# A change to a kernel

A Trainium2 kernel in raw Bass. Each change is traced through the code before it is run; then its result is given, and at the end why.

## The inputs

From the reference program:

~~~python
kernel_name = 'mk_macaron_d1_jaxref_r8_ea3c8a'
_drawn_inputs = setup_inputs
def setup_inputs(seed: int=0):
    np.random.seed(seed)
    _w = jnp.asarray
    def _L0_attn_setup():
        import jax, jax.numpy as jnp
        import numpy as np
        B, S, D_MODEL = (2, 256, 128)
        NUM_HEADS, ATTN_DIM = (16, 64)
        key = jax.random.key(seed)
        ks = jax.random.split(key, 9)
        scale = 1.0 / np.sqrt(D_MODEL)
        states = jax.random.normal(ks[0], (B, S, D_MODEL), dtype=jnp.float32)
        Wq = jax.random.normal(ks[1], (D_MODEL, NUM_HEADS * ATTN_DIM), dtype=jnp.float32) * scale
        bq = jnp.zeros((NUM_HEADS * ATTN_DIM,), dtype=jnp.float32)
        Wk = jax.random.normal(ks[2], (D_MODEL, NUM_HEADS * ATTN_DIM), dtype=jnp.float32) * scale
        bk = jnp.zeros((NUM_HEADS * ATTN_DIM,), dtype=jnp.float32)
        Wv = jax.random.normal(ks[3], (D_MODEL, NUM_HEADS * ATTN_DIM), dtype=jnp.float32) * scale
        bv = jnp.zeros((NUM_HEADS * ATTN_DIM,), dtype=jnp.float32)
        Wo = jax.random.normal(ks[4], (NUM_HEADS * ATTN_DIM, D_MODEL), dtype=jnp.float32) * scale
        bo = jnp.zeros((D_MODEL,), dtype=jnp.float32)
        return {'states': states, 'Wq': Wq, 'bq': bq, 'Wk': Wk, 'bk': bk, 'Wv': Wv, 'bv': bv, 'Wo': Wo, 'bo': bo}
    _L0_attn_in = _L0_attn_setup()
    def _L0_ffn_setup():
        import jax, jax.numpy as jnp
        import numpy as np
        B, S, D = (4, 256, 128)
        E = 8
        DFF = 512
        CAP_FACTOR = 1.25
        key = jax.random.key(seed)
        ks = jax.random.split(key, 4)
        std_gate = float(np.sqrt(0.1 / D))
        inputs = jax.random.normal(ks[0], (B, S, D), dtype=jnp.float32)
        gate_w = jax.random.normal(ks[1], (E, D), dtype=jnp.float32) * std_gate
        w1 = jax.random.normal(ks[2], (E, D, DFF), dtype=jnp.float32) * (1.0 / np.sqrt(D))
        b1 = jnp.zeros((E, DFF), dtype=jnp.float32)
        w2 = jax.random.normal(ks[3], (E, DFF, D), dtype=jnp.float32) * (1.0 / np.sqrt(DFF))
        b2 = jnp.zeros((E, D), dtype=jnp.float32)
        return {'inputs': inputs, 'gate_w': gate_w, 'w1': w1, 'b1': b1, 'w2': w2, 'b2': b2}
    _L0_ffn_in = _L0_ffn_setup()
    _d = {'L0_attn_states': _L0_attn_in['states'], 'L0_attn_Wq': _L0_attn_in['Wq'], 'L0_attn_bq': _L0_attn_in['bq'], 'L0_attn_Wk': _L0_attn_in['Wk'], 'L0_attn_bk': _L0_attn_in['bk'], 'L0_attn_Wv': _L0_attn_in['Wv'], 'L0_attn_bv': _L0_attn_in['bv'], 'L0_attn_Wo': _L0_attn_in['Wo'], 'L0_attn_bo': _L0_attn_in['bo'], 'L0_ffn_gate_w': _L0_ffn_in['gate_w'], 'L0_ffn_w1': _L0_ffn_in['w1'], 'L0_ffn_b1': _L0_ffn_in['b1'], 'L0_ffn_w2': _L0_ffn_in['w2'], 'L0_ffn_b2': _L0_ffn_in['b2']}
    _x0 = _d['L0_attn_states']
    _d['L0_attn_states'] = jax.random.normal(jax.random.fold_in(jax.random.key(seed), 1), (4, 512, 128), dtype=_x0.dtype)
    del _x0
    return _d
def setup_inputs(seed=0):
    import zlib
    import numpy as np
    out = dict(_drawn_inputs(seed))
    spreads = {'L0_attn_bq': (0.0, 0.685),
     'L0_attn_bk': (0.0, 0.8),
     'L0_attn_bv': (0.0, 0.1),
     'L0_attn_bo': (0.0, 0.1),
     'L0_ffn_b1': (0.0, 0.509),
     'L0_ffn_b2': (0.0, 0.385)}
    factors = {}
    for name, (base, spread) in spreads.items():
        noise = np.random.default_rng([zlib.crc32(name.encode()), seed]).standard_normal(out[name].shape)
        drawn = base * np.exp(spread * noise) if base else spread * noise
        out[name] = jnp.asarray(drawn.astype(out[name].dtype))
    for name, factor in factors.items():
        out[name] = (out[name] * factor).astype(out[name].dtype)
    return out
~~~

## The kernel

This version passes the check below. Parts that the changes do not touch are left out, as marked.

~~~python
from contextlib import ExitStack
import numpy as np
import concourse.bass as bass
from concourse import mybir
F32 = mybir.dt.float32
F16 = mybir.dt.float16
BF16 = mybir.dt.bfloat16
U32 = mybir.dt.uint32
ALU = mybir.AluOpType
ACT = mybir.ActivationFunctionType
X_AXIS = mybir.AxisListType.X
ABSMAX = bass.bass_isa.ReduceOp.max
P = 128
NTOK = 2048
NT = 16
GT = 4
NG = NT // GT
GN = GT * P
FIRST = ((0, 4), (4, 4), (8, 8))
NS = len(FIRST)
ROW = P + 1
E = 8
CAP = 320
SLOTS = E * CAP
DFF = 512
FT = DFF // P
NPAIR = 8
HD = 64
EPS = 1e-5
NEG = -30000.0
LN_PSHIFT = float(np.log(16.0))
ROUTE_STEPS = 13
KOFF = [0, 512, 1024, 896]
CHUNKS = [(0, 512, [0]), (512, 512, [1, 3]), (1024, 256, [2])]
ORDER = [(c, h) for c in range(3) for h in range(2)]
POOL_LOWS = [(0, 0), (0, 1), (2, 0), (2, 1)]
V_LOWS = [(1, 0), (1, 1)]
X_STATS, X_APPLY, X_TURN = {0: 2, 1: 3}, {0: 1, 1: 2, 2: 3}, {1: 1, 2: 2, 3: 3}
B1_COL, BQ_COL, BK_COL, BO_COL, GW_COL, ROWS = 0, 32, 40, 48, 49, 57
class Steps:
    def __init__(self, eng, sem, base, total):
        self.eng, self.sem, self.base, self.total, self.k = eng, sem, base, total, 0
    def done(self, ins):
        self.k += 1
        ins.then_inc(self.sem, 1)
        self.eng.wait_ge(self.sem, self.base + self.k)
    def end(self):
        assert self.k == self.total, (self.k, self.total)
def macaron(nc, x_d, wq, bq, wk, bk, wv, bv, wo, bo, gate_w, w1, b1, w2, b2, out):
    ctx = ExitStack()
    with ctx:
        def sb(name, shape, dt):
            return ctx.enter_context(nc.sbuf_tensor(name, shape, dt))
        def bank(name):
            return ctx.enter_context(nc.psum_tensor(name, [P, 512], F32))
        def sem(name):
            return ctx.enter_context(nc.semaphore(name))
        disp = [nc.dram_tensor(f"disp{k}", [SLOTS + NTOK, ROW], F32, kind="Internal").ap() for k in range(2)]
        ytok = [nc.dram_tensor(f"ytok{k}", [NTOK + SLOTS, P], F32, kind="Internal").ap() for k in range(2)]
# ... lines 60 to 62 left out
        X = sb("X", [P, NT, P], F32)
        XN = sb("XN", [P, NT, ROW], F32)
        xa = sb("xa", [P, GT, P], F32)
        G = sb("G", [P, NT, P], F32)
        xT = sb("xT", [P, NT * P], F32)
        XH = sb("XH", [P, NT * P], F16)
        XL = sb("XL", [P, NT * P], F16)
        Wf = sb("Wf", [P, 4096], F32)
        WH = sb("WH", [P, 4096], F16)
        WL = sb("WL", [P, 4096], F16)
# ... lines 73 to 76 left out
        RT = sb("RT", [P, ROWS], F32)
        empty = sb("empty", [P, SLOTS // P, ROW], F32)
        identf = sb("identf", [P, P], F32)
        identb = sb("identb", [P, P], BF16)
        onesb = sb("onesb", [P, P], BF16)
        lower = sb("lower", [P, P], BF16)
        maskn = sb("maskn", [P, P], BF16)
        pick = sb("pick", [P, E], F32)
# ... lines 85 to 116 left out
        wts = sb("wts", [P, NT], F32)
        idx = sb("idx", [P, NT], U32)
        XE = [sb(f"XE{u}", [P, 3, ROW], F32) for u in range(2)]
        nxt = [sb(f"nxt{u}", [P, 3], U32) for u in range(2)]
        who = [sb(f"who{u}", [P, 3], U32) for u in range(2)]
        W1 = [sb(f"W1_{u}", [P, DFF], F32) for u in range(2)]
        W2 = [sb(f"W2_{u}", [P, FT, P], F32) for u in range(2)]
        xeT = sb("xeT", [P, CAP], F32)
        hT = [sb(f"hT{u}", [P, FT, CAP], F32) for u in range(2)]
        Y = [sb(f"Y{u}", [P, 3, P], F32) for u in range(2)]
        am = sb("am", [P, 8], F32)
        Tq = [sb(f"Tq{u}", [P, GN], F32) for u in range(2)]
        Tk = [sb(f"Tk{u}", [P, GN], F32) for u in range(2)]
        Vh = [sb(f"Vh{u}", [P, GT, 2, HD + 1], F16) for u in range(2)]
        Vl = [sb(f"Vl{u}", [P, GT, 2, HD], F16) for u in range(2)]
        Pf = [[sb(f"Pf{h}", [P, 1280], F32) for h in range(2)], [Wf[:, 1280 * h:1280 * (h + 1)] for h in range(2)]]
        Tv = [sb("Tv", [P, GN], F32), Wf[:, 2560:2560 + GN]]
        Ph = [[sb(f"Ph{u}{h}", [P, 1280], F16) for h in range(2)] for u in range(2)]
        Pl = [[sb(f"Pl{u}{h}", [P, 1280], F16) for h in range(2)] for u in range(2)]
        bvr, bvt, bvu = Pf[0][0][:, 0:1024], Ph[0][0][:, 0:1024].bitcast(BF16), Ph[0][1][:, 0:1024].bitcast(BF16)
        rden = [sb(f"rden{h}", [P, GT], F32) for h in range(2)]
        cn = [sb(f"cn{u}", [P, GT, P], F32) for u in range(2)]
        CT = sb("CT", [P, NPAIR, GN], F32)
        yT = sb("yT", [P, GN], F32)
        sc = [bank(f"sc{i}") for i in range(4)]
        pj0, pj1, cx, tT = bank("pj0"), bank("pj1"), bank("cx"), bank("tT")
        hbank = sc
        names = """w_in rows_in b2_in bv_in slots_empty consts bvs_zero bv_zero pool_const rt_ps rt_ready
            carry0 stat_step scale_step var_ready rs_pow xn_ready xa_ready xa_ps xt_ps xt_ready
            logit_ps dl_ready el_ready mask_ready rank_ps rank_read route_step idx_ready scattered
            w1_in0 w1_in1 w2_in0 w2_in1 xe_in0 xe_in1 xe_ps xe_ready h_ps h_ready y_ps y_ready y_sc0 y_sc1
            kept combined passed amax amax_all wscale bv_ready w_split w_ready
            q_ps k_ps v_ps tq tk tv v_hi v_lo
            s_ps exp_done p_hi p_lo_v p_lo_p ctx_ps rden_ready ctxn ct_ps ct_ready wo_ps yt yt_ps x_added
            x_hi x_lo out_done""".split()
        S = {n: sem(n) for n in names}
        w1_in, w2_in = [S["w1_in0"], S["w1_in1"]], [S["w2_in0"], S["w2_in1"]]
        xe_in, y_sc = [S["xe_in0"], S["xe_in1"]], [S["y_sc0"], S["y_sc1"]]
        half = lambda h: slice(HD * h, HD * h + HD)
        gsem = [sem(f"gathered{g}") for g in range(NG)]
        x_in = [sem(f"x_in{k}") for k in range(NS)]
        block = ctx.enter_context(nc.Block())
        def low_part(s, h, c):
            done, lows = ("p_lo_p", POOL_LOWS) if (c, h) in POOL_LOWS else ("p_lo_v", V_LOWS)
            return S[done], len(lows) * s + lows.index((c, h)) + 1
        def score_bank(h, c):
            return sc[2 * h + (c == 1)]
        @block.sync
        def _(sp):
            def load_w1(e, u):
                sp.dma_start(W1[u][:], w1[bass.ds(e, 1), :, :].rearrange("a d f -> (a d) f")).then_inc(w1_in[u], 16)
            def load_w2(e, u):
                sp.dma_start(W2[u][:], w2[bass.ds(e, 1), :, :].rearrange("a (t p) d -> p (a t) d", p=P)).then_inc(w2_in[u], 16)
            def load_tokens(e, u, phase):
                d = disp[phase]
                sp.dma_start(XE[u][:, 0:2, :], d[bass.ds(e * CAP, 2 * P), :].rearrange("(p j) d -> p j d", j=2)).then_inc(xe_in[u], 16)
                sp.dma_start(XE[u][0:CAP - 2 * P, 2, :], d[bass.ds(e * CAP + 2 * P, CAP - 2 * P), :]).then_inc(xe_in[u], 16)
            def fill(phase):
                sp.dma_start(disp[phase][0:SLOTS, :].rearrange("(p j) d -> p j d", p=P), empty[:]).then_inc(S["slots_empty"], 16)
                sp.dma_start(ytok[phase][0:NTOK, :].rearrange("(p j) d -> p j d", p=P), empty[:, 0:NT, 0:P]).then_inc(S["slots_empty"], 16)
            for k, (t0, tiles) in enumerate(FIRST):
                sp.dma_start(X[:, t0:t0 + tiles, :], x_v[:, t0:t0 + tiles, :]).then_inc(x_in[k], 16)
            for phase in range(2):
                if phase:
                    sp.wait_ge(S["y_ps"], E)
                else:
                    sp.wait_ge(S["consts"], 2)
                    fill(0)
                for u in range(2):
                    load_w1(u, u)
                    load_w2(u, u)
                if phase:
                    fill(1)
                sp.wait_ge(S["scattered"], 16 * NT * (phase + 1))
                load_tokens(0, 0, phase)
                load_tokens(1, 1, phase)
                n0 = E * phase
                def first_layer(e, u):
                    sp.wait_ge(S["xe_ready"], n0 + e + 1)
                    load_tokens(e + 2, u, phase)
                    sp.wait_ge(S["h_ps"], FT * (n0 + e + 1))
                    load_w1(e + 2, u)
                def second_layer(e, u):
                    sp.wait_ge(S["y_ps"], n0 + e + 1)
                    load_w2(e + 2, u)
                first_layer(0, 0)
                with sp.Fori(0, E // 2 - 2) as ee:
                    first_layer(2 * ee + 1, 1)
                    second_layer(2 * ee, 0)
                    first_layer(2 * ee + 2, 0)
                    second_layer(2 * ee + 1, 1)
                first_layer(E - 3, 1)
                second_layer(E - 4, 0)
                second_layer(E - 3, 1)
                for u in range(2):
                    sp.wait_ge(y_sc[u], 48 * (E // 2) * (phase + 1))
                for g in range(NG):
                    sp.dma_start(G[:, GT * g:GT * g + GT, :], y_v[phase][:, GT * g:GT * g + GT, :]).then_inc(gsem[g], 16)
            with sp.Fori(0, NG) as g:
                sp.wait_ge(S["combined"], NG + 1 + g)
                sp.dma_start(out_v[:, bass.ds(GT * g, GT), :], X[:, bass.ds(GT * g, GT), :]).then_inc(S["out_done"], 16)
            sp.wait_ge(S["out_done"], 16 * NG)
        @block.gpsimd
        def _(pool):
            pool.memset(mhalf[:], -0.5)
            pool.memset(identf[:], 0.0).then_inc(S["pool_const"], 1)
            pool.memset(identb[:], 0.0).then_inc(S["pool_const"], 1)
            pool.memset(onesb[:], 1.0).then_inc(S["pool_const"], 1)
            pool.memset(maskn[:], 0.0).then_inc(S["pool_const"], 1)
            pool.memset(lower[:], 1.0).then_inc(S["pool_const"], 1)
            pool.wait_ge(S["pool_const"], 5)
            for m in (identf, identb):
                pool.affine_select(out=m[:], in_=m[:], compare_op=ALU.not_equal, fill=1.0, base=0,
                                   pattern=[[-1, P]], channel_multiplier=1)
            pool.affine_select(out=maskn[:], in_=maskn[:], compare_op=ALU.is_ge, fill=NEG, base=0,
                               pattern=[[1, P]], channel_multiplier=-1)
            pool.affine_select(out=lower[:], in_=lower[:], compare_op=ALU.is_ge, fill=0.0, base=0,
                               pattern=[[1, P]], channel_multiplier=-1)
            pool.iota(pick[:], [[-1, E]], base=E, channel_multiplier=0, allow_small_or_imprecise_dtypes=True)
            pool.iota(ebase[:], [[CAP, E]], base=-1, channel_multiplier=0, allow_small_or_imprecise_dtypes=True)
            pool.iota(tok[:], [[P, NT]], base=SLOTS, channel_multiplier=1, allow_small_or_imprecise_dtypes=True)
            pool.iota(number[:], [[P, NT]], base=0, channel_multiplier=1)
            pool.memset(pshift[:], LN_PSHIFT).then_inc(S["consts"], 1)
            pool.memset(empty[:], 0.0).then_inc(S["pool_const"], 1)
            pool.wait_ge(S["pool_const"], 6)
            pool.iota(empty[:, :, P:ROW].bitcast(U32), [[1, SLOTS // P], [1, 1]], base=NTOK,
                      channel_multiplier=SLOTS // P).then_inc(S["consts"], 1)
            def inv_std(n, k0, tiles):
                a = slice(k0, k0 + tiles)
                pool.wait_ge(S["var_ready"], n + 1)
                pool.tensor_tensor(r0[:, a], ve[:, a], mhalf[:, a], ALU.pow).then_inc(S["rs_pow"], 1)
            def dispatch(n, phase, k0, tiles):
                pool.wait_ge(S["idx_ready"], n + 1)
                pool.sem_inc(S["passed"], 1)
                for t in range(k0, k0 + tiles):
                    pool.indirect_dma_start(disp[phase], bass.IndirectOffsetOnAxis(ap=idx[:, t:t + 1], axis=0),
                                            XN[:, t, :], None).then_inc(S["scattered"], 16)
            def experts(phase):
                with pool.Fori(0, E // 2) as ee:
                    for u in range(2):
                        pool.wait_ge(S["y_ready"], E * phase + 2 * ee + u + 1)
                        pool.sem_inc(S["passed"], 1)
                        for j in range(3):
                            m = min(P, CAP - P * j)
                            pool.indirect_dma_start(ytok[phase], bass.IndirectOffsetOnAxis(ap=who[u][0:m, j:j + 1], axis=0),
                                                    Y[u][0:m, j, :], None).then_inc(y_sc[u], 16)
            for k, (t0, tiles) in enumerate(FIRST):
                inv_std(k, t0, tiles)
            pool.memset(bvf[:], 0.0).then_inc(S["bv_zero"], 1)
            pool.memset(bvs[:], 0.0).then_inc(S["bvs_zero"], 1)
            for u in range(2):
                pool.memset(Vh[u][:, :, :, HD:HD + 1], 1.0)
            pool.wait_ge(S["slots_empty"], 32)
            for k, (t0, tiles) in enumerate(FIRST):
                dispatch(k, 0, t0, tiles)
            pool.wait_ge(S["amax"], 1)
            pool.partition_all_reduce(am[:, 1:2], am[:, 0:1], P, ABSMAX).then_inc(S["amax_all"], 1)
            experts(0)
            def low(dst, src, hi, done):
                pool.tensor_tensor(dst, src, hi, ALU.subtract).then_inc(done, 1)
            def v_low(i, u):
                pool.wait_ge(S["v_hi"], i + 1)
                low(Vl[u][:], Tv[u][:].rearrange("p (t h d) -> p t h d", t=GT, h=2), Vh[u][:, :, :, 0:HD], S["v_lo"])
            def p_low(s, u):
                for c, h in POOL_LOWS:
                    a, n, _ = CHUNKS[c]
                    pool.wait_ge(S["p_hi"], 6 * s + 2 * c + h + 1)
                    low(Pl[u][h][:, a:a + n], Pf[u][h][:, a:a + n], Ph[u][h][:, a:a + n], S["p_lo_p"])
            def step(b, r, score=True, between=None):
                i, u = NPAIR * b + r, r % 2
                if between:
                    between()
                if score:
                    p_low(i - 1, 1 - u)
                    v_low(i - 1, 1 - u)
            def batch_inv_std(b):
                inv_std(NS + NG + b, 0, GT)
            def batch_dispatch(b):
                dispatch(NS + b, 1, 0, GT)
            inv_std(NS, 0, GT)
            inv_std(NS + 1, 0, GT)
            for r in range(NPAIR):
                step(0, r, score=r > 0)
                if r in X_STATS:
                    inv_std(NS + X_STATS[r], 0, GT)
            pool.wait_ge(S["slots_empty"], 64)
            for r in range(NPAIR):
                step(1, r)
                if r == 4:
                    batch_inv_std(0)
            for b in range(2, NG):
                for r in range(NPAIR):
                    step(b, r, between=(lambda: batch_dispatch(b - 2)) if r == 3 else None)
                    if r == 4:
                        batch_inv_std(b - 1)
            step(NG, 0)
            batch_dispatch(NG - 2)
            batch_inv_std(NG - 1)
            batch_dispatch(NG - 1)
            experts(1)
        @block.scalar
        def _(act):
            act.sem_inc(S["yt"], 1)
            act.sem_inc(S["ct_ready"], 1)
            act.dma_start(rows[B1_COL:B1_COL + 32, :], b1.rearrange("e (t p) -> (e t) p", p=P)).then_inc(S["rows_in"], 16)
            act.dma_start(rows[BQ_COL:BQ_COL + 8, :], bq.rearrange("(r p) -> r p", p=P)).then_inc(S["rows_in"], 16)
            act.dma_start(rows[BK_COL:BK_COL + 8, :], bk.rearrange("(r p) -> r p", p=P)).then_inc(S["rows_in"], 16)
            act.dma_start(rows[BO_COL:BO_COL + 1, :], bo.rearrange("(r p) -> r p", p=P)).then_inc(S["rows_in"], 16)
            act.dma_start(rows[GW_COL:GW_COL + 8, :], gate_w).then_inc(S["rows_in"], 16)
            act.dma_start(b2bc[:], b2.rearrange("e d -> (e d)").partition_broadcast(P)).then_inc(S["b2_in"], 16)
            act.wait_ge(S["rt_ps"], 1)
            act.activation(RT[:], pj0[:, 0:ROWS], ACT.Copy).then_inc(S["rt_ready"], 1)
            for k, w in enumerate((wq, wk, wv)):
                act.dma_start(Wf[:, 1024 * k:1024 * (k + 1)], w).then_inc(S["w_in"], 16)
            act.dma_start(Wf[:, 3072:4096].rearrange("p (r d) -> p r d", d=P), wo.rearrange("(r p) d -> p r d", p=P)).then_inc(S["w_in"], 16)
            def experts(phase):
                with act.Fori(0, E // 2) as ee:
                    for u in range(2):
                        for ft in range(FT):
                            k = FT * (2 * ee + u) + ft
                            act.wait_ge(S["h_ps"], FT * E * phase + k + 1)
                            act.activation(hT[u][:, ft, :], hbank[ft][:, 0:CAP], ACT.Relu,
                                           bias=RT[:, bass.ds(B1_COL + k, 1)]).then_inc(S["h_ready"], 1)
            def copy_xt(n, g, ps):
                act.wait_ge(S["xt_ps"], n + 1)
                act.activation(xT[:, GN * g:GN * g + GN], ps[:], ACT.Copy).then_inc(S["xt_ready"], 1)
            def exp_logits(n, k0, tiles):
                act.wait_ge(S["dl_ready"], n + 1)
                act.activation(el[:, k0:k0 + tiles], dl[:, k0:k0 + tiles], ACT.Exp).then_inc(S["el_ready"], 1)
            def split_x(g):
                act.wait_ge(S["xa_ps"], g + 1)
                act.activation(XH[:, GN * g:GN * g + GN], tT[:], ACT.Copy).then_inc(S["x_hi"], 1)
# ... lines 349 to 362 left out
            def tanh_qk(i, r):
                u = r % 2
                act.wait_ge(S["q_ps"], i + 1)
                if not (isinstance(i, int) and i < 2):
                    act.wait_ge(S["s_ps"], 6 * (i - 1))
                act.activation(Tq[u][:], pj0[:], ACT.Tanh, bias=RT[:, BQ_COL + r:BQ_COL + r + 1], scale=unscale).then_inc(S["tq"], 1)
                act.wait_ge(S["k_ps"], i + 1)
                act.activation(Tk[u][:], pj1[:], ACT.Tanh, bias=RT[:, BK_COL + r:BK_COL + r + 1], scale=unscale).then_inc(S["tk"], 1)
            def tanh_v(i, u):
                act.wait_ge(S["v_ps"], i + 1)
                if not (isinstance(i, int) and i < 2):
                    act.wait_ge(S["v_lo"], i - 1)
                act.activation(Tv[u][:], pj0[:], ACT.Tanh, scale=unscale).then_inc(S["tv"], 1)
            def v_high(i, u):
                act.wait_ge(S["tv"], i + 1)
                if not (isinstance(i, int) and i < 2):
                    act.wait_ge(S["ctx_ps"], 2 * i - 2)
                act.activation(Vh[u][:, :, :, 0:HD], Tv[u][:].rearrange("p (t h d) -> p t h d", t=GT, h=2),
                               ACT.Copy).then_inc(S["v_hi"], 1)
            def exps(s, u, c):
                a, n, _ = CHUNKS[c]
                for h in range(2):
                    act.wait_ge(S["s_ps"], 6 * s + 2 * c + h + 1)
                    if not (isinstance(s, int) and s < 2):
                        act.wait_ge(*low_part(s - 2, h, c))
                    act.activation(Pf[u][h][:, a:a + n], score_bank(h, c)[:, 0:n], ACT.Exp, scale=0.125,
                                   bias=pshift[:]).then_inc(S["exp_done"], 1)
            def copy_ct(t, r):
                act.wait_ge(S["ct_ps"], t + 1)
                act.activation(CT[:, r, :], tT[:], ACT.Copy).then_inc(S["ct_ready"], 1)
            def out_tanh(b, ps):
                act.wait_ge(S["wo_ps"], b + 1)
                act.activation(yT[:], ps[:], ACT.Tanh, bias=RT[:, BO_COL:BO_COL + 1]).then_inc(S["yt"], 1)
            def step(b, r, project=True, score=True, turn=True, between=None):
                i, u = NPAIR * b + r, r % 2
                if project:
                    tanh_qk(i, r)
                if between:
                    between()
                if score:
                    exps(i - 1, 1 - u, 0)
                    exps(i - 1, 1 - u, 1)
                if project:
                    tanh_v(i, u)
                if score:
                    exps(i - 1, 1 - u, 2)
                if turn:
                    copy_ct(i - 3, (r - 3) % NPAIR)
                if score:
                    v_high(i - 1, 1 - u)
            for r in range(NPAIR):
                step(0, r, score=r > 0, turn=r > 2, between=(lambda: split_x(X_TURN[r])) if r in X_TURN else None)
            for b in range(1, NG):
                between = {3: lambda: out_tanh(b - 1, tT), 6: lambda: copy_xt(NG - 1 + b, 0, tT),
                           7: lambda: exp_logits(NS - 1 + b, 0, GT)}
                for r in range(NPAIR):
                    step(b, r, between=between.get(r))
            step(NG, 0, project=False)
            copy_ct(NPAIR * NG - 2, NPAIR - 2)
            copy_ct(NPAIR * NG - 1, NPAIR - 1)
            out_tanh(NG - 1, pj1)
            copy_xt(2 * NG - 1, 0, tT)
            exp_logits(NS - 1 + NG, 0, GT)
            experts(1)
        @block.tensor
        def _(pe):
            mm = nc.tensor.matmul
            def transpose_group(src, ps, done):
                for t in range(GT):
                    last = nc.tensor.transpose(ps[:, P * t:P * t + P], src[:, t, 0:P], identf[:])
                last.then_inc(done, 1)
            def logits(g, at, ps, done):
                for t in range(GT):
                    o = E * (GT * at + t)
                    last = mm(ps[:, o:o + E], xT[:, P * (GT * g + t):P * (GT * g + t) + P], RT[:, GW_COL:GW_COL + E],
                              start=True, stop=True)
                if done:
                    last.then_inc(S["logit_ps"], 1)
            def rank_tokens(n, k0, tiles, ps):
                pe.wait_ge(S["mask_ready"], n + 1)
                mm(ps[:, 0:tiles * E], lower[:], mask[:, k0:k0 + tiles, :].rearrange("p t e -> p (t e)"), start=True, stop=False)
                for t in range(tiles - 1):
                    mm(ps[:, E * (t + 1):tiles * E].rearrange("p (t e) -> p t e", e=E), onesb[:],
                       mask[:, k0 + t:k0 + t + 1, :].broadcast_to([P, tiles - 1 - t, E]), start=False, stop=t == tiles - 2)
                for t in range(tiles):
                    last = mm(ps[:, tiles * E:(tiles + 1) * E], onesb[:], mask[:, k0 + t, :], start=t == 0, stop=t == tiles - 1)
                last.then_inc(S["rank_ps"], 1)
            def experts(phase):
                def tokens(n, u, cnt):
                    pe.wait_ge(xe_in[u], 32 * (cnt + 1))
                    nc.tensor.transpose(tT[:, 0:P], XE[u][:, 0, 0:P], identf[:])
                    nc.tensor.transpose(tT[:, P:2 * P], XE[u][:, 1, 0:P], identf[:])
                    m = CAP - 2 * P
                    nc.tensor.transpose(tT[:, 2 * P:CAP], XE[u][0:m, 2, 0:P], identf[0:m, 0:m]).then_inc(S["xe_ps"], 1)
                def hidden(n, u, cnt, first=False):
                    pe.wait_ge(w1_in[u], 16 * (cnt + 1))
                    pe.wait_ge(S["xe_ready"], n + 1)
                    for ft in range(FT):
                        if not first:
                            pe.wait_ge(S["h_ready"], FT * (n - 1) + ft + 1)
                        mm(hbank[ft][:, 0:CAP], W1[u][:, P * ft:P * ft + P], xeT[:], start=True, stop=True).then_inc(S["h_ps"], 1)
                def outputs(n, u, cnt):
                    pe.wait_ge(w2_in[u], 16 * (cnt + 1))
                    ybank = (pj0, pj1)[u]
                    for j, m in enumerate((P, P, CAP - 2 * P)):
                        for ft in range(FT):
                            if j == 0:
                                pe.wait_ge(S["h_ready"], FT * n + ft + 1)
                            last = mm(ybank[0:m, P * j:P * j + P], hT[u][:, ft, P * j:P * j + m], W2[u][:, ft, :],
                                      start=ft == 0, stop=ft == FT - 1)
                    last.then_inc(S["y_ps"], 1)
                n0, c0 = E * phase, E // 2 * phase
                tokens(n0, 0, c0)
                hidden(n0, 0, c0, first=True)
                tokens(n0 + 1, 1, c0)
                with pe.Fori(0, E // 2 - 1) as ee:
                    for u in range(2):
                        n = n0 + 2 * ee + u
                        hidden(n + 1, 1 - u, c0 + ee + u)
                        tokens(n + 2, u, c0 + ee + 1)
                        outputs(n, u, c0 + ee)
                hidden(n0 + E - 1, 1, c0 + E // 2 - 1)
                outputs(n0 + E - 2, 0, c0 + E // 2 - 1)
                pe.wait_ge(S["y_ready"], n0 + E - 2)
                outputs(n0 + E - 1, 1, c0 + E // 2 - 1)
            pe.wait_ge(S["consts"], 1)
            pe.wait_ge(S["rows_in"], 80)
            nc.tensor.transpose(pj0[:, 0:ROWS], rows[:], identf[0:ROWS, 0:ROWS]).then_inc(S["rt_ps"], 1)
            pe.wait_ge(S["rt_ready"], 1)
            lbank, rbank = (pj0, cx, sc[2]), (pj1, sc[3], tT)
            def turn_first(g):
                pe.wait_ge(S["xn_ready"], g + 1)
                if g >= 2:
                    pe.wait_ge(S["xt_ready"], g - 1)
                transpose_group(XN[:, GT * g:GT * g + GT], sc[g % 2], S["xt_ps"])
            def first_logits(g, k):
                t0, tiles = FIRST[k]
                pe.wait_ge(S["xt_ready"], g + 1)
                logits(g, g - t0 // GT, lbank[k], GT * (g + 1) == t0 + tiles)
            turn_first(0)
            first_logits(0, 0)
            turn_first(1)
            first_logits(1, 1)
            rank_tokens(0, *FIRST[0], rbank[0])
            turn_first(2)
            turn_first(3)
            first_logits(2, 2)
            rank_tokens(1, *FIRST[1], rbank[1])
            first_logits(3, 2)
            rank_tokens(2, *FIRST[2], rbank[2])
            experts(0)
            def norm_x(g):
                pe.wait_ge(S["xa_ready"], g + 1)
                if g:
                    pe.wait_ge(S["x_lo"], g)
                transpose_group(xa, tT, S["xa_ps"])
            norm_x(0)
            def wpart(w, lowpart, r):
                return (WL if lowpart else WH)[:, 1024 * w + P * r:1024 * w + P * r + P]
            TERMS = ((0, 0), (1, 0), (0, 1))
            def qk(i, b, r):
                first = isinstance(i, int) and i == 0
                if r == 0:
                    pe.wait_ge(S["x_lo"], b + 1)
                if not first:
                    pe.wait_ge(S["tv"], i)
                for w, ps, done in ((0, pj0, "q_ps"), (1, pj1, "k_ps")):
                    if w and not first:
                        pe.wait_ge(S["tk"], i)
                    if w and r == 0 and not first:
                        pe.wait_ge(S["rank_read"], NS + b - 1)
                    for t, (wl, xl) in enumerate(TERMS):
                        last = mm(ps[:], wpart(w, wl, r), (XL if xl else XH)[:, bass.ds(GN * b, GN)],
                                  start=t == 0, stop=t == 2)
                    last.then_inc(S[done], 1)
            def v(i, b, r):
                pe.wait_ge(S["tq"], i + 1)
                for t in range(GT):
                    o = pj0[:, P * t:P * t + P]
                    for k, (wl, xl) in enumerate(TERMS):
                        mm(o, (XL if xl else XH)[:, bass.ds(GN * b + P * t, P)], wpart(2, wl, r), start=k == 0, stop=False)
                    last = mm(o, onesb[:], bvs[:, P * r:P * r + P], start=False, stop=True)
                last.then_inc(S["v_ps"], 1)
            def scores(s, u, c, bank_read=None):
                first = isinstance(s, int) and s == 0
                if c == 0:
                    pe.wait_ge(S["tq"], s + 1)
# ... lines 550 to 557 left out
                for kt in kts:
                    o, w = KOFF[kt] - a, GN - P * kt
                    for h in range(2):
                        mm(score_bank(h, c)[:, o:o + w], Tk[u][half(h), P * kt:P * kt + P], Tq[u][half(h), P * kt:GN],
                           start=kt == kts[0], stop=False)
                for h in range(2):
                    for kt in kts:
                        o = KOFF[kt] - a
                        last = mm(score_bank(h, c)[:, o:o + P], identb[:], maskn[:], start=False, stop=kt == kts[-1])
                    last.then_inc(S["s_ps"], 1)
            def context(c, u, h):
# ... lines 569 to 572 left out
                pe.wait_ge(*low_part(c, h, 1))
                if h or not (isinstance(c, int) and c == 0):
                    pe.wait_ge(S["ctxn"], 2 * c + h)
                for qt in range(GT):
                    o = (HD + 1) * qt
                    for kt in range(qt + 1):
                        a = KOFF[kt] + P * (qt - kt)
                        mm(cx[:, o:o + HD + 1], Ph[u][h][:, a:a + P], Vh[u][:, kt, h, :], start=kt == 0, stop=False)
                        mm(cx[:, o:o + HD], Ph[u][h][:, a:a + P], Vl[u][:, kt, h, :], start=False, stop=False)
                        last = mm(cx[:, o:o + HD + 1], Pl[u][h][:, a:a + P], Vh[u][:, kt, h, :], start=False, stop=kt == qt)
                last.then_inc(S["ctx_ps"], 1)
            def tt_free(t):
                pe.wait_ge(S["ct_ready"], t + 1)
            def context_t(t, u):
                pe.wait_ge(S["ctxn"], 2 * t + 2)
                tt_free(t)
                transpose_group(cn[u], tT, S["ct_ps"])
            def project_out(b, ps, first=0, end=NPAIR):
                tt_free(NPAIR * b + end)
                for r in range(first, end):
                    last = mm(ps[:], Wf[:, 3072 + P * r:3072 + P * r + P], CT[:, r, :], start=r == 0, stop=r == NPAIR - 1)
                if end == NPAIR:
                    last.then_inc(S["wo_ps"], 1)
            def turn_out(b):
                pe.wait_ge(S["yt"], b + 2)
                for t in range(GT):
                    last = nc.tensor.transpose(tT[:, P * t:P * t + P], yT[:, P * t:P * t + P], identf[:])
                last.then_inc(S["yt_ps"], 1)
            def turn_batch(b):
                pe.wait_ge(S["xn_ready"], NG + b + 1)
                transpose_group(XN, tT, S["xt_ps"])
            def route_logits(b, ps):
                pe.wait_ge(S["xt_ready"], NG + b + 1)
                logits(0, 0, ps, True)
            def rank_batch(b, ps):
                rank_tokens(NS + b, 0, GT, ps)
            def step(b, r, project=True, score=True, mix=True, turn=True, early=None, late=None, end=None,
                     c1_read=None, tt_read=None):
                i, u = NPAIR * b + r, r % 2
# ... lines 612 to 637 left out
                    end()
            pe.wait_ge(S["w_split"], E)
            pe.wait_ge(S["bv_ready"], 8)
            for r in range(NPAIR):
                turned = r in X_TURN
                step(0, r, score=r > 0, mix=r > 1, turn=r > 2, early=(lambda: norm_x(X_TURN[r])) if turned else None,
                     tt_read=(S["x_lo"], NG) if r == 3 else None)
            for b in range(1, NG):
                early = {3: lambda: project_out(b - 1, tT), 4: lambda: turn_out(b - 1), 6: lambda: turn_batch(b - 1)}
                tt_read = {3: (S["yt"], b + 1),
                           4: (S["x_added"], b),
                           6: (S["xt_ready"], NG + b)}
                late = {7: lambda: rank_batch(b - 1, pj1)}
                end = {6: lambda: route_logits(b - 1, sc[1])}
                c1_read = {7: (S["dl_ready"], NS + b)}
                for r in range(NPAIR):
                    step(b, r, early=early.get(r), late=late.get(r), end=end.get(r),
                         c1_read=c1_read.get(r), tt_read=tt_read.get(r))
            step(NG, 0, project=False)
            pairs = NPAIR * NG
            pe.wait_ge(S["rank_read"], NS + NG - 1)
            project_out(NG - 1, pj1, 0, 6)
            context_t(pairs - 2, 0)
            context(pairs - 1, 1, 0)
            context(pairs - 1, 1, 1)
            project_out(NG - 1, pj1, 6, 7)
            context_t(pairs - 1, 1)
            project_out(NG - 1, pj1, 7, 8)
            turn_out(NG - 1)
            pe.wait_ge(S["x_added"], NG)
            turn_batch(NG - 1)
            route_logits(NG - 1, sc[1])
            rank_batch(NG - 1, sc[3])
            experts(1)
        @block.vector
        def _(dve):
            cnt = {"ln": 0}
            def ln_stats(n, first_tile, k0, tiles):
                s = Steps(dve, S["stat_step"], 2 * n, 2)
                dve.memset(spare[:], 0.0)
                for t in range(tiles):
                    last = dve.bn_stats(st[:, k0 + t, :], X[:, bass.ds(first_tile + t, 1), :].rearrange("p a d -> p (a d)"))
                s.done(last)
                dve.memset(spare[:], 0.0)
                for t in range(k0, k0 + tiles):
                    last = dve.bn_aggr(mv[:, t, :], st[:, t, :])
                s.done(last)
                a = slice(k0, k0 + tiles)
                dve.tensor_scalar(ve[:, a], mv[:, a, 1], EPS, None, ALU.add).then_inc(S["var_ready"], 1)
                s.end()
            def ln_scale(n, k0, tiles):
                s = Steps(dve, S["scale_step"], 3 * n, 3)
                dve.wait_ge(S["rs_pow"], n + 1)
                a = slice(k0, k0 + tiles)
                s.done(dve.tensor_tensor(ra[:, a], r0[:, a], r0[:, a], ALU.mult))
                s.done(dve.scalar_tensor_tensor(rb[:, a], ra[:, a], -0.5, ve[:, a], ALU.mult, ALU.mult))
                s.done(dve.scalar_tensor_tensor(rstd[:, a], rb[:, a], 1.5, r0[:, a], ALU.add, ALU.mult))
                s.end()
            def ln_apply(dst, first_tile, k0, tiles, done):
                for t in range(tiles):
                    xt = X[:, bass.ds(first_tile + t, 1), :].rearrange("p a d -> p (a d)")
                    last = dve.tensor_scalar(dst[:, t, 0:P], xt, mv[:, k0 + t, 0:1], rstd[:, k0 + t:k0 + t + 1],
                                             ALU.subtract, ALU.mult)
                last.then_inc(done, 1)
            def choose(s, n, k0, tiles, ps):
                a = slice(k0, k0 + tiles)
                lg = ps[:, 0:tiles * E].rearrange("p (t e) -> p t e", e=E)
                wide = lambda v: v[:, a].unsqueeze(2).broadcast_to([P, tiles, E])
                dve.wait_ge(S["logit_ps"], n + 1)
                s.done(dve.tensor_reduce(mx[:, a], lg, X_AXIS, ALU.max))
                dve.tensor_tensor(dl[:, a], lg, wide(mx), ALU.subtract).then_inc(S["dl_ready"], 1)
                dve.wait_ge(S["dl_ready"], n + 1)
                s.done(dve.tensor_scalar(m0[:, a], dl[:, a], 0.0, None, ALU.is_equal))
                s.done(dve.tensor_tensor(ms[:, a], m0[:, a], pick[:].unsqueeze(1).broadcast_to([P, tiles, E]), ALU.mult))
                s.done(dve.tensor_reduce(m2[:, a], ms[:, a], X_AXIS, ALU.max))
                dve.tensor_tensor(mask[:, a], ms[:, a], wide(m2), ALU.is_equal).then_inc(S["mask_ready"], 1)
            def place(s, n, first_tile, k0, tiles, ps):
                a = slice(k0, k0 + tiles)
                every = lambda v: v[:].unsqueeze(1).broadcast_to([P, tiles, E])
                tiles_at = bass.ds(first_tile, tiles)
                dve.wait_ge(S["mask_ready"], n + 1)
                dve.tensor_tensor(bases[:, a], every(ebase), mask[:, a], ALU.mult)
                dve.wait_ge(S["rank_ps"], n + 1)
                s.done(dve.tensor_tensor(pos[:, a], ps[:, 0:tiles * E].rearrange("p (t e) -> p t e", e=E), every(carry), ALU.add))
                dve.tensor_reduce(base[:, a], bases[:, a], X_AXIS, ALU.add)
                dve.tensor_tensor(carry[:], carry[:], ps[:, tiles * E:(tiles + 1) * E], ALU.add).then_inc(S["rank_read"], 1)
                s.done(dve.tensor_tensor(ranks[:, a], pos[:, a], mask[:, a], ALU.mult))
                s.done(dve.tensor_reduce(rank[:, a], ranks[:, a], X_AXIS, ALU.add))
# ... lines 726 to 728 left out
                s.done(dve.tensor_tensor(sk[:, a], sd[:, a], keep[:, a], ALU.mult))
                dve.tensor_tensor(idx[:, a], sk[:, a], tok[:, tiles_at], ALU.add).then_inc(S["idx_ready"], 1)
                dve.wait_ge(S["el_ready"], n + 1)
                s.done(dve.tensor_reduce(se[:, a], el[:, a], X_AXIS, ALU.add))
                s.done(dve.reciprocal(pr[:, a], se[:, a]))
                s.done(dve.scalar_tensor_tensor(wts[:, tiles_at], pr[:, a], 0.5, keep[:, a], ALU.mult, ALU.mult))
                s.end()
            def experts(phase):
                m = CAP - 2 * P
                def tokens(n, u, cnt):
                    dve.wait_ge(xe_in[u], 32 * (cnt + 1))
                    dve.tensor_copy(nxt[u][:, 0:2], XE[u][:, 0:2, P:ROW].rearrange("p j a -> p (j a)").bitcast(U32))
                    dve.tensor_copy(nxt[u][0:m, 2:3], XE[u][0:m, 2, P:ROW].bitcast(U32))
                    dve.wait_ge(S["xe_ps"], n + 1)
                    dve.tensor_copy(xeT[:], tT[:, 0:CAP]).then_inc(S["xe_ready"], 1)
                def keep_numbers(n, u, cnt):
                    dve.wait_ge(S["xe_ready"], n + 1)
                    if not (isinstance(cnt, int) and cnt == 0):
                        dve.wait_ge(y_sc[u], 48 * cnt)
                    dve.tensor_copy(who[u][:, 0:2], nxt[u][:, 0:2])
                    dve.tensor_copy(who[u][0:m, 2:3], nxt[u][0:m, 2:3]).then_inc(S["kept"], 1)
                def outputs(n, e, u):
                    yb = (pj0, pj1)[u]
                    dve.wait_ge(S["y_ps"], n + 1)
                    bias = b2bc[:, bass.ds(P * e, P)]
                    dve.tensor_tensor(Y[u][:, 0:2, :], yb[:, 0:2 * P].rearrange("p (j d) -> p j d", j=2),
                                      bias.unsqueeze(1).broadcast_to([P, 2, P]), ALU.add)
                    dve.tensor_tensor(Y[u][0:m, 2, :], yb[0:m, 2 * P:3 * P], b2bc[0:m, bass.ds(P * e, P)],
                                      ALU.add).then_inc(S["y_ready"], 1)
                def split_weights(e):
                    part = bass.ds(512 * e, 512)
                    dve.tensor_scalar(WH[:, part], Wf[:, part], am[:, 4:5], None, ALU.mult).then_inc(S["w_ready"], 1)
                    dve.wait_ge(S["w_ready"], e + 1)
                    dve.scalar_tensor_tensor(WL[:, part], Wf[:, part], am[:, 4:5], WH[:, part], ALU.mult,
                                             ALU.subtract).then_inc(S["w_split"], 1)
                n0, c0 = E * phase, E // 2 * phase
                tokens(n0, 0, c0)
                tokens(n0 + 1, 1, c0)
                def pair(ee, last):
                    for u in range(2):
                        e = 2 * ee + u
                        keep_numbers(n0 + e, u, c0 + ee)
                        if not last:
                            dve.wait_ge(S["kept"], n0 + e + 1)
                            tokens(n0 + e + 2, u, c0 + ee + 1)
                        if phase == 0:
                            split_weights(e)
                        outputs(n0 + e, e, u)
                pair(0, False)
                with dve.Fori(1, E // 2 - 1) as ee:
                    pair(ee, False)
                pair(E // 2 - 1, True)
            def combine(phase, g):
                dve.wait_ge(gsem[g], 16 * (phase + 1))
                for t in range(GT * g, GT * g + GT):
                    last = dve.scalar_tensor_tensor(X[:, t, :], G[:, t, :], wts[:, t:t + 1], X[:, t, :], ALU.mult, ALU.add)
                last.then_inc(S["combined"], 1)
            dve.memset(carry[:], 0.0).then_inc(S["carry0"], 1)
            def first_stats(k):
                dve.wait_ge(x_in[k], 16)
                ln_stats(k, FIRST[k][0], *FIRST[k])
            def first_apply(k):
                t0, tiles = FIRST[k]
                ln_scale(k, t0, tiles)
                for t in range(t0, t0 + tiles, GT):
                    ln_apply(XN[:, t:t + GT], t, t, GT, S["xn_ready"])
            steps = [Steps(dve, S["route_step"], ROUTE_STEPS * k, ROUTE_STEPS) for k in range(NS)]
            def first_choose(k):
                choose(steps[k], k, *FIRST[k], (pj0, cx, sc[2])[k])
            def first_place(k):
                place(steps[k], k, FIRST[k][0], *FIRST[k], (pj1, sc[3], tT)[k])
# ... lines 800 to 842 left out
            def x_stats(g):
                combine(0, g)
                dve.wait_ge(S["combined"], g + 1)
                ln_stats(NS + g, GT * g, 0, GT)
            def x_apply(g):
                ln_scale(NS + g, 0, GT)
                if g:
                    dve.wait_ge(S["xa_ps"], g)
                ln_apply(xa, GT * g, 0, GT, S["xa_ready"])
            def x_low(g):
                dve.wait_ge(S["x_hi"], g + 1)
                dve.tensor_tensor(XL[:, GN * g:GN * g + GN], tT[:], XH[:, GN * g:GN * g + GN], ALU.subtract).then_inc(S["x_lo"], 1)
# ... lines 855 to 858 left out
            def split_high(s, u, c):
                a, n, _ = CHUNKS[c]
                for h in range(2):
                    dve.wait_ge(S["exp_done"], 6 * s + 2 * c + h + 1)
                    if not (isinstance(s, int) and s < 2):
                        dve.wait_ge(S["ctx_ps"], 2 * (s - 2) + h + 1)
                    dve.tensor_copy(Ph[u][h][:, a:a + n], Pf[u][h][:, a:a + n]).then_inc(S["p_hi"], 1)
            def split_low(s, u):
                for c, h in V_LOWS:
                    a, n, _ = CHUNKS[c]
                    dve.wait_ge(S["p_hi"], 6 * s + 2 * c + h + 1)
                    dve.tensor_tensor(Pl[u][h][:, a:a + n], Pf[u][h][:, a:a + n], Ph[u][h][:, a:a + n],
                                      ALU.subtract).then_inc(S["p_lo_v"], 1)
            def normalise(c, u, h):
                heads = cx[:, 0:GT * (HD + 1)].rearrange("p (t d) -> p t d", d=HD + 1)
                dve.wait_ge(S["ctx_ps"], 2 * c + h + 1)
                dve.reciprocal(rden[h][:], heads[:, :, HD]).then_inc(S["rden_ready"], 1)
                if h == 0 and not (isinstance(c, int) and c < 2):
                    dve.wait_ge(S["ct_ps"], c - 1)
                dve.wait_ge(S["rden_ready"], 2 * c + h + 1)
                dve.tensor_tensor(cn[u][:, :, HD * h:HD * h + HD], heads[:, :, 0:HD],
                                  rden[h][:].unsqueeze(2).broadcast_to([P, GT, HD]), ALU.mult).then_inc(S["ctxn"], 1)
            def step(b, r, score=True, mix=True, turn=True, between=None, late=None):
                i, u = NPAIR * b + r, r % 2
                if turn:
# ... lines 884 to 897 left out
            def add_out(b):
                dve.wait_ge(S["yt_ps"], b + 1)
                xg = X[:, bass.ds(GT * b, GT), :]
                dve.tensor_tensor(xg, xg, tT[:].rearrange("p (t d) -> p t d", d=P), ALU.add).then_inc(S["x_added"], 1)
                dve.wait_ge(S["x_added"], b + 1)
            def norm_batch(n, g):
                ln_scale(NS + NG - 1 + n, 0, GT)
                dve.wait_ge(S["scattered"], 16 * (NT + GT * g))
                dve.tensor_copy(XN[:, 0:GT, P:ROW].rearrange("p t a -> p (t a)").bitcast(U32), number[:, bass.ds(GT * g, GT)])
                ln_apply(XN, GT * g, 0, GT, S["xn_ready"])
            for r in range(NPAIR):
                def between():
                    if r in X_TURN:
                        x_low(X_TURN[r])
                    if r in X_APPLY:
                        x_apply(X_APPLY[r])
# ... lines 914 to 917 left out
            def batch_stats(b):
                ln_stats(NS + NG + b, GT * b, 0, GT)
            def batch_place(b, s, ps):
                place(s, NS + b, GT * b, 0, GT, ps)
            for b in range(1, NG):
                for r in range(NPAIR):
                    if r == 7:
                        s = Steps(dve, S["route_step"], ROUTE_STEPS * (NS + b - 1), ROUTE_STEPS)
                    step(b, r, between={4: lambda: add_out(b - 1), 5: lambda: norm_batch(b, b - 1),
                                        7: lambda: choose(s, NS + b - 1, 0, GT, sc[1])}.get(r),
                         late=(lambda: batch_place(b - 1, s, pj1)) if r == 7 else None)
                    if r == 4:
# ... lines 930 to 936 left out
            norm_batch(NG, NG - 1)
            s = Steps(dve, S["route_step"], ROUTE_STEPS * (NS + NG - 1), ROUTE_STEPS)
            choose(s, NS + NG - 1, 0, GT, sc[1])
            batch_place(NG - 1, s, sc[3])
            experts(1)
            for g in range(NG):
                combine(1, g)
_INS = ["L0_attn_states", "L0_attn_Wq", "L0_attn_bq", "L0_attn_Wk", "L0_attn_bk", "L0_attn_Wv", "L0_attn_bv",
        "L0_attn_Wo", "L0_attn_bo", "L0_ffn_gate_w", "L0_ffn_w1", "L0_ffn_b1", "L0_ffn_w2", "L0_ffn_b2"]
def kernel(**inputs):
# ... lines 947 to 950 left out
    for name in _INS:
        a = np.ascontiguousarray(inputs[name])
        arrays[f"in_{name}"] = a
        args.append(nc.dram_tensor(f"in_{name}", a.shape, mybir.dt.from_np(a.dtype), kind="ExternalInput").ap())
    args.append(nc.dram_tensor("out", (4, 512, 128), F32, kind="ExternalOutput").ap())
# ... lines 956 to 959 left out
~~~

## The check

Each version is built for the chip and then run in the instruction-level simulator with its race detector on. The run must end, and the outputs must be finite and agree with the reference within bounds. A version can fail by a data race, a semaphore race, a deadlock, NaN or inf, wrong values, a read of memory that it has not written, or a refusal by the build. The simulator fills memory that was never written with NaN and refuses most reads of bytes that still belong to an earlier tile.

## Change 1, to the kernel above

~~~diff
--- before.py
+++ after.py
@@ -143,7 +143,7 @@
         hbank = sc
         names = """w_in rows_in b2_in bv_in slots_empty consts bvs_zero bv_zero pool_const rt_ps rt_ready
             carry0 stat_step scale_step var_ready rs_pow xn_ready xa_ready xa_ps xt_ps xt_ready
-            logit_ps dl_ready el_ready mask_ready rank_ps rank_read route_step idx_ready scattered
+            logit_ps dl_ready el_ready mask_ready rank_ps rank_read route_step nearly idx_ready scattered
             w1_in0 w1_in1 w2_in0 w2_in1 xe_in0 xe_in1 xe_ps xe_ready h_ps h_ready y_ps y_ready y_sc0 y_sc1
             kept combined passed amax amax_all wscale bv_ready w_split w_ready
             q_ps k_ps v_ps tq tk tv v_hi v_lo
@@ -249,6 +249,8 @@
                 pool.wait_ge(S["idx_ready"], n + 1)
                 pool.sem_inc(S["passed"], 1)
                 for t in range(k0, k0 + tiles):
+                    if n == NS - 1 and t == NT - 1:
+                        pool.sem_inc(S["nearly"], 1)
                     pool.indirect_dma_start(disp[phase], bass.IndirectOffsetOnAxis(ap=idx[:, t:t + 1], axis=0),
                                             XN[:, t, :], None).then_inc(S["scattered"], 16)
             def experts(phase):
@@ -313,6 +315,7 @@
             batch_dispatch(NG - 2)
             batch_inv_std(NG - 1)
             batch_dispatch(NG - 1)
+            pool.sem_inc(S["nearly"], 1)
             experts(1)
         @block.scalar
         def _(act):
@@ -427,6 +430,10 @@
         @block.tensor
         def _(pe):
             mm = nc.tensor.matmul
+            def keep_busy(count):
+                for _ in range(count):
+                    mm(cx[:].rearrange("p (t n) -> p t n", t=GT), onesb[:], lower[:].unsqueeze(1).broadcast_to([P, GT, P]),
+                       start=True, stop=True)
             def transpose_group(src, ps, done):
                 for t in range(GT):
                     last = nc.tensor.transpose(ps[:, P * t:P * t + P], src[:, t, 0:P], identf[:])
@@ -510,12 +517,16 @@
             rank_tokens(1, *FIRST[1], rbank[1])
             first_logits(3, 2)
             rank_tokens(2, *FIRST[2], rbank[2])
+            pe.wait_ge(S["nearly"], 1)
+            keep_busy(15)
             experts(0)
             def norm_x(g):
                 pe.wait_ge(S["xa_ready"], g + 1)
                 if g:
                     pe.wait_ge(S["x_lo"], g)
                 transpose_group(xa, tT, S["xa_ps"])
+            pe.wait_ge(S["var_ready"], NS + 1)
+            keep_busy(7)
             norm_x(0)
             def wpart(w, lowpart, r):
                 return (WL if lowpart else WH)[:, 1024 * w + P * r:1024 * w + P * r + P]
@@ -664,10 +675,13 @@
             context_t(pairs - 1, 1)
             project_out(NG - 1, pj1, 7, 8)
             turn_out(NG - 1)
+            keep_busy(20)
             pe.wait_ge(S["x_added"], NG)
             turn_batch(NG - 1)
             route_logits(NG - 1, sc[1])
             rank_batch(NG - 1, sc[3])
+            pe.wait_ge(S["nearly"], 2)
+            keep_busy(16)
             experts(1)
         @block.vector
         def _(dve):
~~~

### Trace

1. Hunks in order.
   - The names string gains `nearly`, one more semaphore.
   - Pool `dispatch`: at n == NS-1 and t == NT-1, `pool.sem_inc(S["nearly"], 1)` before the last indirect DMA.
   - Pool tail: a second `sem_inc` of `nearly` after `batch_dispatch(NG - 1)`.
   - PE: new helper `keep_busy(count)`, which writes all 512 fp32 columns of bank `cx` from `onesb` and `lower`.
   - PE: wait `nearly` >= 1 and `keep_busy(15)` before `experts(0)`.
   - PE: wait `var_ready` >= NS+1 = 4 and `keep_busy(7)` before `norm_x(0)`.
   - PE: `keep_busy(20)` after `turn_out(NG - 1)`.
   - PE: wait `nearly` >= 2 and `keep_busy(16)` before `experts(1)`.

2. Operand legality. `cx` is [P, 512] fp32, one 2 KiB bank; the rearranged view is [128, 4, 128], contiguous. The stationary operand `onesb` is [128, 128] bf16. The moving operand is `lower[:].unsqueeze(1).broadcast_to([P, GT, P])`, 4 x 128 = 512 columns with a zero step in a free dimension; its partition dimension steps one row as normal. The Trainium skill's PSUM page limits one matmul output to one bank of 512 fp32, and 512 fits exactly. The argument order (out, stationary, moving) matches `rank_tokens`. Nothing here is illegal.

3. Are `onesb` and `lower` written first? `onesb` is covered by `pool.wait_ge(S["pool_const"], 5)`. `lower` gets memset 1.0, then `affine_select` after that wait. `consts` reaches 1 on the later memset of `pshift`. Each Pool core runs its share in order, and that memset's completion joins all eight cores, so `lower` is complete when `pe.wait_ge(S["consts"], 1)` passes. That wait precedes every `keep_busy`. Neither tensor has a printed later writer. Sums are at most 128, finite.

4. `nearly` counts. `FIRST` gives dispatch(0,0,0,4), (1,0,4,4), (2,0,8,8). Only n = 2 reaches t = 15, since NS-1 = 2; the trip t = 8..14 adds nothing. `batch_dispatch` passes n = NS + b = 3..6, so the condition is never met there. Total: 1 after phase 0, 2 at the tail. Both increments come from Pool, outside any `Fori`.

5. Can the wait for 1 deadlock? Pool must pass `slots_empty` >= 32 (`fill(0)`, needing only `consts` 2) and `idx_ready` >= 3. The third `idx_ready` comes from `place` for k = 2, which waits `rank_ps` >= 3. PE issues `rank_tokens(2, ...)` just before the new wait, so its increment does not lie behind that wait. `expert` tokens, `amax` and `partition_all_reduce` come after the dispatch on Pool. No cycle.

6. Can the wait for 2 deadlock or be met by the wrong increment? The second increment follows `dispatch(6, ...)`, waiting `idx_ready` >= 7. That needs `batch_place(NG - 1, s, sc[3])`, which needs `rank_ps` 7 from `rank_batch(NG - 1, sc[3])`, issued before the wait on PE. `experts(1)` on Pool comes after the increment. The first wait is long past by then, because `rank_ps` 7 is itself issued by PE after that wait; the second increment is therefore ordered behind it, and no semaphore race arises.

7. `var_ready` >= 4. DVE alone increments it: three `first_stats`, then `ln_stats(NS + 0, ...)`. Some callers lie in lines left out. The old next wait, `xa_ready` >= 1, needs `x_apply(0)` -> `ln_scale(NS, ...)` -> `rs_pow` >= 4 -> Pool `inv_std(NS, 0, GT)` -> `var_ready` >= 4. The new wait asks only for something the following wait already required. It cannot add a cycle.

8. Does `keep_busy(15)` overwrite `cx` while it is still being read? `lbank` is `(pj0, cx, sc[2])`, so `cx` holds the logits for k = 1, and `choose` reads it twice: the max reduction, closed by `s.done`, and the `dl` subtraction, closed by `dve.wait_ge(S["dl_ready"], n + 1)`. Only later is `mask` written with `mask_ready`. PE's `rank_tokens(1, ...)` waits `mask_ready` >= 2, before the busy work. Later `choose` operations use `dl`, not `cx`. Both reads are ordered, so there is neither overwrite nor bank collision.

9. `keep_busy(7)`: between the two early bursts, `experts(0)` uses `tT`, `sc`, `pj0`, `pj1`, not `cx`. The next printed reader of `cx` is `normalise`, and it waits `ctx_ps`, raised by `context` on PE after its own writes. The middle of DVE's setup is left out, so no claim is made about it beyond the printed uses.

10. Can busy values leak into the first `context`? Each query tile begins with `start=kt == 0`. The first matmul of qt = 0 clears the bank's bits and overwrites columns 0..64; the qt = 1 group starts at 65 likewise. Busy sums in `cx` are overwritten, not added. Matmuls complete in program order, as the Trainium skill's TensorE page states, and all of these use 128 rows, so no two row tiles write the bank together.

11. `keep_busy(20)`: the last reader is `normalise` for c = 31, halves 0 and 1. `context_t(pairs - 1, 1)` waits `ctxn` >= 2*31 + 2 = 64. The half-1 product increments `ctxn` on completion, and its reciprocal, the other reader, is waited through `rden_ready` first. Hence 64 means every read of `cx` is finished. `turn_out` and the burst follow on PE. `add_out` reads `tT`, another bank.

12. `keep_busy(16)`: after step 11 no printed code reads `cx`; the last batch uses `sc[1]` and `sc[3]`, and `experts(1)` uses `tT`, `sc`, `pj0`, `pj1`. Bursts raise no semaphore, so every existing count (`xe_ps`, `h_ps`, `y_ps`, `ctx_ps`) is unchanged. The new waits only delay PE, and no wait was removed.

13. Weighing: no fault was found. The riskiest access is the burst after `turn_out(NG - 1)`, writing `cx` just after the last normalisation; `pe.wait_ge(S["ctxn"], 2 * t + 2)` with t = 31 closes it. The first burst is closed by `mask_ready` >= 2. The remaining doubt lies in left-out DVE lines that could touch `cx`. The forecast is a pass with unchanged output values.

Verdict before the run: it passes the check (chance of passing: 93 in 100).

### Result

The version passed the check. It also gave the right result on a Trainium2 chip.

## Why change 1 passed

A near version failed with a semaphore race:

~~~text
SemaphoreRace: PE (I-2140) waits for semaphore $129 scattered >= 208, which can be met by Pool (I-331) (incremented it to 16), Pool (I-334) (incremented it to 32), Pool (I-337) (incremented it to 48), Pool (I-340) (incremented it to 64), Pool (I-345) (incremented it to 80), Pool (I-348) (incremented it to 96), Pool (I-351) (incremented it to 112), Pool (I-354) (incremented it to 128), Pool (I-359) (incremented it to 144), Pool (I-362) (incremented it to 160), Pool (I-365) (incremented it to 176), Pool (I-368) (incremented it to 192), Pool (I-371) (incremented it to 208) and also by Pool (I-340) (incremented it to 64), Pool (I-345) (incremented it to 80), Pool (I-348) (incremented it to 96),  [cut]
~~~

From that version to this one:

~~~diff
--- before.py
+++ after.py
@@ -144,5 +144,5 @@
         names = """w_in rows_in b2_in bv_in slots_empty consts bvs_zero bv_zero pool_const rt_ps rt_ready
             carry0 stat_step scale_step var_ready rs_pow xn_ready xa_ready xa_ps xt_ps xt_ready
-            logit_ps dl_ready el_ready mask_ready rank_ps rank_read route_step idx_ready scattered
+            logit_ps dl_ready el_ready mask_ready rank_ps rank_read route_step nearly idx_ready scattered
             w1_in0 w1_in1 w2_in0 w2_in1 xe_in0 xe_in1 xe_ps xe_ready h_ps h_ready y_ps y_ready y_sc0 y_sc1
             kept combined passed amax amax_all wscale bv_ready w_split w_ready
@@ -250,4 +250,6 @@
                 pool.sem_inc(S["passed"], 1)
                 for t in range(k0, k0 + tiles):
+                    if n == NS - 1 and t == NT - 1:
+                        pool.sem_inc(S["nearly"], 1)
                     pool.indirect_dma_start(disp[phase], bass.IndirectOffsetOnAxis(ap=idx[:, t:t + 1], axis=0),
                                             XN[:, t, :], None).then_inc(S["scattered"], 16)
@@ -314,4 +316,5 @@
             batch_inv_std(NG - 1)
             batch_dispatch(NG - 1)
+            pool.sem_inc(S["nearly"], 1)
             experts(1)
         @block.scalar
@@ -515,6 +518,6 @@
             first_logits(3, 2)
             rank_tokens(2, *FIRST[2], rbank[2])
-            pe.wait_ge(S["scattered"], 16 * (NT - 3))
-            keep_busy(17)
+            pe.wait_ge(S["nearly"], 1)
+            keep_busy(15)
             experts(0)
             def norm_x(g):
@@ -678,6 +681,6 @@
             route_logits(NG - 1, sc[1])
             rank_batch(NG - 1, sc[3])
-            pe.wait_ge(S["scattered"], 16 * (2 * NT - 1))
-            keep_busy(14)
+            pe.wait_ge(S["nearly"], 2)
+            keep_busy(16)
             experts(1)
         @block.vector
~~~

The easiest place to break was the signal that starts the busy matmuls. It now waits on `pe.wait_ge(S["nearly"], 1)`, and `nearly` is raised only by Pool's `pool.sem_inc(S["nearly"], 1)`, once before the last phase-0 scatter and once at the tail. The second comes after `dispatch(6, ...)`, which needs `rank_ps` 7, and PE issues the matmuls raising that after the first wait. Only one increment can meet value 1.

The near version waited on `S["scattered"], 16 * (NT - 3)`, which is 208, while all 16 phase-0 scatters may be in flight. The message lists thirteen of them as one set that meets it (I-331 to I-371, 13 × 16 = 208) and then another set beginning at I-340; the rest is cut. The rule comes from the message (a wait that different increments can meet). The Trainium skill's DMA page explains it: DMAs finish independently and an intermediate count does not tell which landed. The second near wait, 16 × 31 = 496, has the same form; no message names it. The old busy matmuls read only `onesb` and `lower`, so harm to values is unlikely; the near version on a chip is not run.

The bank `cx` is kept safe by `mask_ready` >= 2 before the first burst and `ctxn` >= 64 before the third.

The trace in hindsight. The forecast was right. Steps 4 and 6 decided it: Pool is the sole source of `nearly`, and the second increment lies behind the first wait. Steps 8 and 11 closed the `cx` reads, with 2 × 31 + 2 = 64 recounted.

Step 5 has one false phrase: "`expert` tokens ... come after the dispatch on Pool". The `tokens` functions run on PE and DVE, and the loads on the sync queue; Pool runs `experts(0)`. The conclusion stands.

Steps 5, 7 and 9 lean on DVE call sites that are left out, and steps 7 and 9 say so. The pass settles, for this version, the doubt that those lines race on `cx`.

To carry over. When a wait is added on a DMA semaphore at fewer than all the increments in flight, check whether different DMAs can meet the count. A separate semaphore raised by the issuing engine marks how far issue has got, but says nothing of landed data for DMAs that the engine has not waited for.
